# A change to a kernel

A Trainium2 kernel in Tile. Each change is traced through the code before it is run; then its result is given, and at the end why.

## The inputs

The reference program's inputs, by name, type and shape:

~~~text
L0_attn_a_x: float32 [2, 2048, 512]
L0_attn_a_W_rvk: float32 [1536, 512]
L0_attn_a_W_out: float32 [512, 512]
L0_attn_a_time_decay: float32 [512]
L0_attn_a_time_first: float32 [512]
L0_attn_b_in_proj_w: float32 [2048, 512]
L0_attn_b_conv_w: float32 [1024, 1, 4]
L0_attn_b_conv_b: float32 [1024]
L0_attn_b_x_proj_w: float32 [160, 1024]
L0_attn_b_dt_proj_w: float32 [1024, 128]
L0_attn_b_dt_proj_b: float32 [1024]
L0_attn_b_A_log: float32 [1024, 16]
L0_attn_b_D_param: float32 [1024]
L0_attn_b_out_proj_w: float32 [512, 1024]
L0_ffn_lut: float32 [16]
L0_ffn_gate_idx: int32 [1376, 512]
L0_ffn_up_idx: int32 [1376, 512]
L0_ffn_down_idx: int32 [512, 1376]
~~~

## The kernel

This version passes the check below.

~~~python
from contextlib import ExitStack
import concourse.bass as bass
import concourse.tile as tile
from concourse import mybir
from concourse.masks import make_identity
from concourse._compat import with_exitstack
F32 = mybir.dt.float32
I32 = mybir.dt.int32
AF = mybir.ActivationFunctionType
ALU = mybir.AluOpType
PSUM = bass.MemoryType.PSUM
DRAM = bass.MemoryType.DRAM
P = 128
NTOK = 4096
SEQ = 2048
C = 512
KC = C // P
FF = 1376
NF = (FF + P - 1) // P
NLUT = 16
DI = 1024
ND = DI // P
NS = 16
RK = 128
KCONV = 4
EPS = 1e-5
TA = 512
TB = 256
SLOTS = 32
NQ = NS // 4
TINY = 1e27
HUGE = 1e30
def rows(i):
    return min(P, FF - i * P)
class Line:
    def __init__(self):
        self.items = []
    def at(self, t, fn, *args):
        self.items.append((t, len(self.items), fn, args))
    def emit(self):
        for _, _, fn, args in sorted(self.items, key=lambda item: item[:2]):
            fn(*args)
@with_exitstack
def block_kernel(ctx: ExitStack, tc: tile.TileContext, a: dict, out: bass.AP):
    nc = tc.nc
    V, S, G, PE = nc.vector, nc.scalar, nc.gpsimd, nc.tensor
    const = ctx.enter_context(tc.tile_pool(name="const", bufs=1))
    dram = ctx.enter_context(tc.tile_pool(name="dram", bufs=1, space=DRAM))
    ident = const.tile([P, P], F32, name="ident")
    make_identity(nc, ident)
    mhalf = const.tile([P, 4], F32, name="mhalf")
    G.memset(mhalf, -0.5)
    lut = const.tile([P, NLUT], F32, name="lut")
    nc.sync.dma_start(lut, a["lut"].partition_broadcast(P))
    wff = [dram.tile([P, 3 * C], F32, name=f"wff{i}") for i in range(NF)]
    x1d = [dram.tile([TA, C], F32, name=f"x1d{i}") for i in range(NTOK // TA)]
    with ExitStack() as pa:
        wpool = pa.enter_context(tc.tile_pool(name="a_w", bufs=1))
        xp = pa.enter_context(tc.tile_pool(name="a_x", bufs=2))
        xnp = pa.enter_context(tc.tile_pool(name="a_xn", bufs=2))
        small = pa.enter_context(tc.tile_pool(name="a_small", bufs=2))
        carp = pa.enter_context(tc.tile_pool(name="a_car", bufs=2))
        wk = pa.enter_context(tc.tile_pool(name="a_wk", bufs=11))
        lp = pa.enter_context(tc.tile_pool(name="a_lut", bufs=1))
        mmp = pa.enter_context(tc.tile_pool(name="a_mm", bufs=5, space=PSUM))
        lkp = pa.enter_context(tc.tile_pool(name="a_lk", bufs=3, space=PSUM))
        wcol = wpool.tile([P, KC], F32, name="wcol")
        ucol = wpool.tile([P, KC], F32, name="ucol")
        nc.sync.dma_start(wcol, a["time_decay"])
        nc.sync.dma_start(ucol, a["time_first"])
        S.activation(wcol, wcol, AF.Exp)
        V.tensor_scalar(wcol, wcol, -1.0, None, ALU.mult)
        wu = wpool.tile([P, KC], F32, name="wu")
        nwu = wpool.tile([P, KC], F32, name="nwu")
        V.tensor_tensor(wu, wcol, ucol, ALU.add)
        V.tensor_scalar(nwu, wu, -1.0, None, ALU.mult)
        wrvk = wpool.tile([P, KC, 3 * C], F32, name="wrvk")
        wout = wpool.tile([P, KC, C], F32, name="wout")
        first = xp.tile([P, TA // P, C], F32, tag="x", name="x")
        nc.sync.dma_start(first, a["x"][:TA, :].rearrange("(j p) c -> p j c", p=P))
        for k in range(KC):
            nc.sync.dma_start(wrvk[:, k, :], a["w_rvk"][k * P : (k + 1) * P, :])
        nc.sync.dma_start(wout, a["w_out"].rearrange("(k p) d -> p k d", p=P))
        poly = wpool.tile([P, NLUT], I32, name="poly")
        V.tensor_copy(poly, lut.bitcast(I32))
        for k in range(4):
            half = poly.rearrange("p (a t b) -> p a t b", t=2, b=1 << k)
            V.tensor_tensor(half[:, :, 1, :], half[:, :, 1, :], half[:, :, 0, :], ALU.bitwise_xor)
        AA = dict(k=-1.258, r=-0.633, v=-0.836, head=-1.029, sig=-0.383, top=-0.977, e1=-0.75,
                  e2=-0.62, state=-0.495, vb=-0.271, car=-0.075, num=0.253, den=0.229, rec=0.247,
                  y=0.413, x=-3.46, stats=-3.029, stat=0.083, each=0.062, copy=0.119, fmul=0.867,
                  opened=-3.355, mean=-2.71, scale=-2.177, turn=-2.106, out=3.964, outs=0.02,
                  add=0.188, bits=(-3.02, 29.13), marks=(-4.09, 10.75), ahead=0.503, ff=(11.44,
                  31.66), ffln=10.705, fgate=0.559, fdown=2.36, times=0.284)
        NBITS = 8
        line = Line()
        def run(steps):
            next(steps, None)
        def spread(t, n):
            return [t[0] + (t[1] - t[0]) * (i + 0.5) / n for i in range(n)]
        def lookup(i):
            def it(name, bufs=1):
                return lp.tile([P, 3 * C], I32, tag=name, name=name, bufs=bufs)
            ix = it("m3")
            nc.sync.dma_start(ix, a["idx"][i])
            yield
            m = []
            for k in range(4):
                m.append(ix if k == 3 else it(f"m{k}"))
                V.tensor_scalar(m[k], ix, 31 - k, 31, ALU.logical_shift_left,
                                ALU.arith_shift_right)
                yield
            m01 = it("m01")
            V.tensor_tensor(m01, m[0], m[1], ALU.bitwise_and)
            yield
            t = it("t", 2)
            for hi in (3, 2, 1, 0):
                c = [poly[:, 4 * hi + n : 4 * hi + n + 1] for n in range(4)]
                to = t if hi == 3 else it("g")
                V.tensor_scalar(to, m[0], c[1], c[0], ALU.bitwise_and, ALU.bitwise_xor)
                yield
                V.scalar_tensor_tensor(to, m[1], c[2], to, ALU.bitwise_and, ALU.bitwise_xor)
                yield
                V.scalar_tensor_tensor(to, m01, c[3], to, ALU.bitwise_and, ALU.bitwise_xor)
                yield
                if hi == 1:
                    V.tensor_tensor(to, to, m[2], ALU.bitwise_and)
                    yield
                if hi < 3:
                    V.tensor_tensor(t, t, to, ALU.bitwise_xor)
                    yield
                if hi > 1:
                    V.tensor_tensor(t, t, m[5 - hi], ALU.bitwise_and)
                    yield
            nc.sync.dma_start(wff[i], t.bitcast(F32))
        BF16 = mybir.dt.bfloat16
        rest = wpool.tile([P, NLUT], F32, name="rest")
        wide = wpool.tile([P, NLUT], F32, name="wide")
        V.tensor_copy(rest, lut)
        pieces = wpool.tile([P, 3, NLUT, P], BF16, name="pieces")
        for q in range(3):
            piece = wpool.tile([P, NLUT], BF16, name=f"piece{q}")
            V.tensor_copy(piece, rest)
            V.tensor_copy(wide, piece)
            V.tensor_tensor(rest, rest, wide, ALU.subtract)
            for j in range(NLUT):
                S.activation(pieces[:, q, j, :], ident, AF.Copy, scale=wide[:, j : j + 1])
        def lookup_pe(i, times):
            box = {}
            def load():
                ix = lp.tile([P, 3 * C], I32, tag="ix", name="ix", bufs=2)
                nc.sync.dma_start(ix, a["idx"][i])
                box["ix"] = ix
            def cast():
                box["ixb"] = lp.tile([P, 3 * C], BF16, tag="ixb", name="ixb", bufs=1)
                S.copy(box["ixb"], box["ix"])
            def mark(j):
                box[j] = lp.tile([P, 3 * C], BF16, tag="one", name="one", bufs=3)
                V.tensor_scalar(box[j], box["ixb"], float(j), None, ALU.is_equal)
            def add(j):
                if j == 0:
                    box["w"] = [lkp.tile([P, C], F32, tag="lk", name="lk") for _ in range(3)]
                for q in range(3):
                    for b in range(3):
                        PE.matmul(box["w"][b], lhsT=pieces[:, q, j, :], rhs=box[j][:, b * C : (b + 1) * C],
                                  start=(j == 0 and q == 0), stop=(j == NLUT - 1 and q == 2))
            def take():
                t = lp.tile([P, 3 * C], I32, tag="t", name="t", bufs=2)
                for b in range(3):
                    S.copy(t.bitcast(F32)[:, b * C : (b + 1) * C], box["w"][b])
                nc.sync.dma_start(wff[i], t.bitcast(F32))
            line.at(times[0] - 1.0, load)
            line.at(times[0] - AA["ahead"] - 0.03, cast)
            for j in range(NLUT):
                line.at(times[j] - AA["ahead"], mark, j)
                line.at(times[j], add, j)
            line.at(times[-1] + 0.03, take)
        def layernorm(t, n, rows_of, box):
            def stats(j):
                if j == 0:
                    box["st"] = small.tile([P, n, 6], F32, tag=f"st{n}", name="st")
                    box["mv"] = small.tile([P, n, 2], F32, tag=f"mv{n}", name="mv")
                V.bn_stats(box["st"][:, j, :], rows_of(j))
                V.bn_aggr(box["mv"][:, j, :], box["st"][:, j, :])
            def mean():
                mv = box["mv"]
                rs = box["rs"] = small.tile([P, n, 1], F32, tag=f"rs{n}", name="rs")
                nm = box["nm"] = small.tile([P, n, 1], F32, tag=f"nm{n}", name="nm")
                G.tensor_scalar(rs, mv[:, :, 1:2], EPS, None, ALU.add)
                G.tensor_tensor(rs[:, :, 0], rs[:, :, 0], mhalf[:, :n], ALU.pow)
                G.tensor_tensor(nm, rs, mv[:, :, 0:1], ALU.mult)
                G.tensor_scalar(nm, nm, -1.0, None, ALU.mult)
            def scale(j):
                box["xn", j] = xnp.tile([P, C], F32, tag="xn", name="xn")
                S.activation(box["xn", j], rows_of(j), AF.Identity, bias=box["nm"][:, j, :],
                             scale=box["rs"][:, j, :])
            def turn(j):
                tr = box["tr", j] = mmp.tile([P, KC, P], F32, tag="mm", name="tr")
                for k in range(KC):
                    PE.transpose(tr[:, k, :], box["xn", j][:, k * P : (k + 1) * P], ident)
            def copy(j):
                S.copy(box["xnT"][:, :, j * P : (j + 1) * P], box["tr", j])
            line.at(t + AA["mean"], mean)
            for j in range(n):
                d = AA["each"] * j
                line.at(t + AA["stats"] + AA["stat"] * j, stats, j)
                line.at(t + AA["scale"] + d, scale, j)
                line.at(t + AA["turn"] + d, turn, j)
                line.at(t + AA["turn"] + d + AA["copy"], copy, j)
        def feed_forward(order, times):
            nj = TB // P
            x1 = x1d[0][:TB, :].rearrange("(j p) c -> p j c", p=P)
            box, ws, gus, hs = {}, {}, {}, {}
            def load():
                box["x"] = lp.tile([P, nj, C], F32, tag="fx", name="fx")
                nc.sync.dma_start(box["x"], x1)
                box["xnT"] = lp.tile([P, KC, TB], F32, tag="fT", name="fT")
            def fetch(n):
                w = lp.tile([P, 3 * C], I32, tag="ix", name="w", bufs=2).bitcast(F32)
                nc.sync.dma_start(w, wff[order[n]])
                ws[n] = w
            def gate(n):
                m = rows(order[n])
                if n == 0:
                    box["po"] = [lkp.tile([P, C], F32, tag="lk", name="po") for _ in range(nj)]
                gus[n] = lkp.tile([P, 2, TB], F32, tag="lk", name="gu")
                for d in range(2):
                    wd = ws[n][:, d * C : (d + 1) * C].rearrange("p (k f) -> p k f", k=KC)
                    for k in range(KC):
                        PE.matmul(gus[n][:m, d, :], lhsT=wd[:, k, :m], rhs=box["xnT"][:, k, :],
                                  start=(k == 0), stop=(k == KC - 1))
            def unit(n):
                m = rows(order[n])
                h = hs[n] = lp.tile([P, TB], F32, tag="fh", name="fh", bufs=2)
                S.activation(h[:m], gus[n][:m, 0, :], AF.Silu)
            def mul(n):
                m = rows(order[n])
                V.tensor_tensor(hs[n][:m], hs[n][:m], gus[n][:m, 1, :], ALU.mult)
            def down(n):
                m = rows(order[n])
                for j in range(nj):
                    PE.matmul(box["po"][j], lhsT=hs[n][:m, j * P : (j + 1) * P],
                              rhs=ws[n][:m, 2 * C :], start=(n == 0), stop=(n == NF - 1))
            def close():
                for j in range(nj):
                    V.tensor_tensor(box["x"][:, j, :], box["x"][:, j, :], box["po"][j], ALU.add)
                nc.sync.dma_start(x1, box["x"])
            line.at(AA["ffln"] + AA["stats"] - 0.5, load)
            layernorm(AA["ffln"], nj, lambda j: box["x"][:, j, :], box)
            for n, t in enumerate(times):
                line.at(t - 0.8, fetch, n)
                line.at(t, gate, n)
                line.at(t + AA["fgate"], unit, n)
                line.at(t + AA["fmul"], mul, n)
                line.at(t + AA["fdown"], down, n)
            line.at(times[-1] + AA["fdown"] + 0.1, close)
        def chunk(ci, t):
            box = {"nxt": {}}
            cars[ci] = box
            def load():
                box["x"] = xp.tile([P, TA // P, C], F32, tag="x", name="x")
                nc.sync.dma_start(
                    box["x"], a["x"][ci * TA : (ci + 1) * TA, :].rearrange("(j p) c -> p j c", p=P)
                )
            def open_():
                box["xnT"] = xp.tile([P, KC, TA], F32, tag="xnT", name="xnT")
            def out_(j):
                po = box["po", j] = mmp.tile([P, C], F32, tag="mm", name="po")
                for k in range(KC):
                    PE.matmul(po, lhsT=box["yT"][:, k, j * P : (j + 1) * P], rhs=wout[:, k, :],
                              start=(k == 0), stop=(k == KC - 1))
            def add(j):
                V.tensor_tensor(box["x"][:, j, :], box["x"][:, j, :], box["po", j], ALU.add)
                if j == TA // P - 1:
                    nc.sync.dma_start(x1d[ci].rearrange("(j p) c -> p j c", p=P), box["x"])
            if ci:
                line.at(t + AA["x"], load)
            else:
                box["x"] = first
            line.at(t + AA["opened"], open_)
            layernorm(t, TA // P, lambda j: box["x"][:, j, :], box)
            for c in range(KC):
                block(ci, c, t + c, box)
            for j in range(TA // P):
                line.at(t + AA["out"] + AA["outs"] * j, out_, j)
                line.at(t + AA["out"] + AA["outs"] * j + AA["add"], add, j)
        def block(ci, c, t, chunk):
            old, new = slice(0, TA), slice(1, TA + 1)
            w1 = wcol[:, c : c + 1]
            box = {}
            def proj(which):
                ps = box[which] = mmp.tile([P, TA], F32, tag="mm", name="ps")
                lo = which * C + c * P
                for k in range(KC):
                    PE.matmul(ps, lhsT=wrvk[:, k, lo : lo + P], rhs=chunk["xnT"][:, k, :],
                              start=(k == 0), stop=(k == KC - 1))
            def tile_(name):
                box[name] = wk.tile([P, TA], F32, tag="wk", name=name)
                return box[name]
            def sig():
                S.activation(tile_("sig"), box[0], AF.Sigmoid)
            def head():
                st3 = box["st3"] = wk.tile([P, 3, TA + 1], F32, tag="opq", name="opq", bufs=2)
                box["o"], box["p"], box["q"] = (st3[:, d, :] for d in range(3))
                if ci % (SEQ // TA) == 0:
                    V.memset(st3[:, 0, 0:1], -1e38)
                    V.memset(st3[:, 1:3, 0], 0.0)
                else:
                    S.copy(st3[:, :, 0], cars[ci - 1]["nxt"][:, :, c])
            def top():
                o = box["o"]
                V.tensor_tensor_scan(o[:, new], w1.to_broadcast([P, TA]), box[2], o[:, 0:1],
                                     ALU.add, ALU.max)
                V.scalar_tensor_tensor(tile_("e"), o[:, old], w1, box[2], ALU.add, ALU.subtract)
            def weights():
                a2 = box["a2"] = mmp.tile([P, TA], F32, tag="mm", name="a2")
                b2, e = tile_("b2"), box["e"]
                S.activation(b2, e, AF.Relu)
                S.activation(b2, b2, AF.Exp, scale=-1.0)
                S.activation(a2, e, AF.Relu, scale=-1.0)
                S.activation(a2, a2, AF.Exp, scale=-1.0)
            def weights_y():
                bb, aa, e = tile_("bb"), tile_("aa"), box["e"]
                S.activation(bb, e, AF.Relu, bias=nwu[:, c : c + 1])
                S.activation(bb, bb, AF.Exp, scale=-1.0)
                S.activation(aa, e, AF.Relu, bias=wu[:, c : c + 1], scale=-1.0)
                S.activation(aa, aa, AF.Exp, scale=-1.0)
            def state():
                bv, p, q = tile_("bv"), box["p"], box["q"]
                V.tensor_tensor(bv, box["b2"], box[1], ALU.mult)
                V.tensor_tensor_scan(p[:, new], box["a2"], bv, p[:, 0:1], ALU.mult, ALU.add)
                V.tensor_tensor_scan(q[:, new], box["a2"], box["b2"], q[:, 0:1], ALU.mult, ALU.add)
            def vb():
                V.tensor_tensor(tile_("vb"), box["bb"], box[1], ALU.mult)
            def car():
                if c == 0:
                    chunk["nxt"] = carp.tile([P, 3, KC], F32, tag="car", name="car")
                S.copy(chunk["nxt"][:, :, c], box["st3"][:, :, TA])
            def den():
                d = tile_("d")
                G.tensor_tensor(d, box["aa"], box["q"][:, old], ALU.mult)
                G.tensor_tensor(d, d, box["bb"], ALU.add)
            def num():
                aa, vb = box["aa"], box["vb"]
                G.tensor_tensor(aa, aa, box["p"][:, old], ALU.mult)
                G.tensor_tensor(vb, aa, vb, ALU.add)
                G.tensor_tensor(vb, vb, box["sig"], ALU.mult)
            def rec():
                r, d2 = tile_("rec"), mmp.tile([P, TA], F32, tag="mm", name="d2")
                S.activation(r, box["d"], AF.Ln)
                S.copy(d2, box["d"])
                S.activation(r, r, AF.Exp, scale=-1.0)
                box["d2"] = d2
            def times_rec():
                G.tensor_tensor(box["vb"], box["vb"], box["rec"], ALU.mult)
            def y():
                if c == 0:
                    chunk["yT"] = xp.tile([P, KC, TA], F32, tag="yT", name="yT", bufs=1)
                d2 = box["d2"]
                V.scalar_tensor_tensor(d2, d2, -1.0, box["rec"], ALU.mult, ALU.mult)
                V.scalar_tensor_tensor(chunk["yT"][:, c, :], d2, 2.0, box["vb"], ALU.add, ALU.mult)
            for name, which in (("k", 2), ("r", 0), ("v", 1)):
                line.at(t + AA[name], proj, which)
            for name, fn in (("head", head), ("sig", sig), ("top", top), ("e1", weights), ("e2", weights_y),
                             ("state", state), ("vb", vb), ("car", car), ("num", num), ("den", den),
                             ("rec", rec), ("times", times_rec), ("y", y)):
                line.at(t + AA[name], fn)
        cars = {}
        for ci in range(NTOK // TA):
            chunk(ci, KC * ci)
        npe = NF - NBITS
        done = []
        pt = spread(AA["marks"], npe * NLUT)
        for i in range(npe):
            lookup_pe(i, pt[NLUT * i : NLUT * (i + 1)])
            done.append((pt[NLUT * (i + 1) - 1], i))
        NSTEP = 23
        bt = spread(AA["bits"], NBITS * NSTEP)
        for i in range(NBITS):
            steps, ts = lookup(npe + i), bt[NSTEP * i : NSTEP * (i + 1)]
            line.at(ts[0] - (0.35 if i == 0 else 8.5 * (bt[1] - bt[0])), run, steps)
            for t in ts + [ts[-1] + 0.001]:
                line.at(t, run, steps)
            done.append((ts[-1], npe + i))
        feed_forward([i for _, i in sorted(done)], spread(AA["ff"], NF))
        with tc.manual_schedule():
            line.emit()
    with ExitStack() as pb:
        NWS, LEAD = 18, 8.0
        wpool = pb.enter_context(tc.tile_pool(name="b_w", bufs=1))
        xp = pb.enter_context(tc.tile_pool(name="b_x", bufs=8))
        wsp = pb.enter_context(tc.tile_pool(name="b_ws", bufs=NWS))
        tp = pb.enter_context(tc.tile_pool(name="b_T", bufs=4))
        hp = pb.enter_context(tc.tile_pool(name="b_h", bufs=7))
        up = pb.enter_context(tc.tile_pool(name="b_u", bufs=2))
        dp = pb.enter_context(tc.tile_pool(name="b_d", bufs=2))
        dbp = pb.enter_context(tc.tile_pool(name="b_db", bufs=6))
        accp = pb.enter_context(tc.tile_pool(name="b_acc", bufs=6))
        bcp = pb.enter_context(tc.tile_pool(name="b_bc", bufs=2))
        sgp = pb.enter_context(tc.tile_pool(name="b_sg", bufs=3))
        wk = pb.enter_context(tc.tile_pool(name="b_wk", bufs=2))
        small = pb.enter_context(tc.tile_pool(name="b_small", bufs=2))
        bcd_p = pb.enter_context(tc.tile_pool(name="b_bcd", bufs=2, space=DRAM))
        mmp = pb.enter_context(tc.tile_pool(name="b_mm", bufs=5, space=PSUM))
        dap = pb.enter_context(tc.tile_pool(name="b_dA", bufs=3, space=PSUM))
        cw = wpool.tile([P, ND, KCONV], F32, name="cw")
        cb = wpool.tile([P, ND], F32, name="cb")
        dtb = wpool.tile([P, ND], F32, name="dtb")
        dcol = wpool.tile([P, ND], F32, name="dcol")
        acol = wpool.tile([P, ND, NS], F32, name="acol")
        for tl, nm in ((cw, "conv_w"), (cb, "conv_b"), (dtb, "dt_b"), (dcol, "D"), (acol, "A_log")):
            nc.sync.dma_start(tl, a[nm])
        S.activation(acol, acol, AF.Exp)
        V.tensor_scalar(acol, acol, -1.0, -1.0 / TINY, ALU.mult, ALU.min)
        hst = wpool.tile([P, ND, NS], F32, name="hst")
        h0 = wpool.tile([P, ND, NS], F32, name="h0")
        G.memset(hst, 0.0)
        cst = wpool.tile([P, ND, KCONV - 1], F32, name="cst")
        wxp = wpool.tile([P, ND, RK + 2 * NS], F32, name="wxp")
        wdt = wpool.tile([P, DI], F32, name="wdt")
        nc.sync.dma_start(wxp, a["x_proj"].rearrange("(k p) d -> p k d", p=P))
        nc.sync.dma_start(wdt, a["dt_proj"])
        nchunk = NTOK // TB
        NJ = TB // P
        AT = dict(total=0.13, y=1.08, decay=1.1, grow=1.5, fold=2.75, gates=(2.59, 0.82, 24.96,
                  26.99), front=(6.05, 6.48, 7.41, 8.16), f2=(8.75, 8.93, 12.67, 14.17, 14.38,
                  16.88), f1=(21.88, 21.98, 24.35, 24.27, 29.8, 25.63), f2d=16.39, f1d=30.14,
                  x=11.42, step0=20.87, step1=9.48, step=2.56, exp=0.62, log=1.16, fix=2.12,
                  du=3.52, carry=3.52, zero=4.38, proj=2.49, frontln=3.04, f2ln=5.92, f1ln=18.95,
                  store=29.71, taps=1.03, conv=0.04, unit=1.86, add=0.6, silu=-0.29, hT=0.36,
                  scale=0.19, turn=0.82, g1ln=-5.01, g1=0.94, g1s=1.17, late=7.66, step1a=-5.72,
                  ahead=12.53, spread=2.01, gsilu=0.64)
        line = Line()
        xs = {}
        def mm(name="ps"):
            return mmp.tile([P, 2, TB], F32, tag="mm", name=name)
        class Stream:
            def __init__(self):
                self.wanted = []
            def piece(self, first, last, src):
                box = {}
                self.wanted.append((first, len(self.wanted), last, src, box))
                return box
            def lay(self):
                self.wanted.sort(key=lambda p: p[:2])
                free = []
                for n, (first, _, last, src, box) in enumerate(self.wanted):
                    t = first - LEAD
                    if n >= NWS:
                        t = max(t, max(free[: n - NWS + 1]) + 0.001)
                    assert t < first, (n, t, first)
                    free.append(last)
                    line.at(t, self.load, src, box)
            def load(self, src, box):
                box["w"] = wsp.tile([P, C], F32, tag="w", name="w")
                nc.sync.dma_start(box["w"], src)
        stream = Stream()
        def load_x(ci):
            xs[ci] = []
            for j in range(NJ):
                x1 = xp.tile([P, C], F32, tag="x", name="x")
                r = (ci * TB + j * P) % TA
                nc.sync.dma_start(x1, x1d[(ci * TB + j * P) // TA][r : r + P, :])
                xs[ci].append(x1)
        def store_x(ci):
            for j in range(NJ):
                r = ci * TB + j * P
                nc.sync.dma_start(out[r : r + P, :], xs[ci][j])
            del xs[ci]
        def ln(t, ci, box):
            def stats():
                box["xnT"] = tp.tile([P, KC, TB], F32, tag="xnT", name="xnT")
                st = small.tile([P, NJ, 6], F32, tag="st", name="st")
                mv = small.tile([P, NJ, 2], F32, tag="mv", name="mv")
                rs = small.tile([P, NJ, 1], F32, tag="rs", name="rs")
                for j in range(NJ):
                    V.bn_stats(st[:, j, :], xs[ci][j])
                    V.bn_aggr(mv[:, j, :], st[:, j, :])
                G.tensor_scalar(rs, mv[:, :, 1:2], EPS, None, ALU.add)
                G.tensor_tensor(rs[:, :, 0], rs[:, :, 0], mhalf[:, :NJ], ALU.pow)
                nrs = small.tile([P, NJ, 1], F32, tag="nrs", name="nrs")
                G.tensor_scalar(nrs, rs, -1.0, None, ALU.mult)
                box["mv"], box["rs"], box["nrs"] = mv, rs, nrs
            def scale(j):
                box["xn", j] = wk.tile([P, C], F32, tag="xn", name="xn")
                nm = small.tile([P, 1], F32, tag=f"nm{j}", name="nm")
                S.activation(nm, box["mv"][:, j, 0:1], AF.Copy, scale=box["nrs"][:, j, :])
                S.activation(box["xn", j], xs[ci][j], AF.Identity, bias=nm, scale=box["rs"][:, j, :])
            def turn(j):
                tr = mmp.tile([P, KC, P], F32, tag="mm", name="tr")
                for k in range(KC):
                    PE.transpose(tr[:, k, :], box["xn", j][:, k * P : (k + 1) * P], ident)
                S.copy(box["xnT"][:, :, j * P : (j + 1) * P], tr)
            line.at(t, stats)
            for j in range(NJ):
                line.at(t + AT["scale"] + 0.1 * j, scale, j)
                line.at(t + AT["turn"] + 0.1 * j, turn, j)
        def residual(times, ci, lhsT, src):
            po, n = [], len(times)
            w = [stream.piece(t, t + 0.01, src(i)) for i, t in enumerate(times)]
            def first():
                for j in range(NJ):
                    po.append(mmp.tile([P, C], F32, tag="mm", name="po"))
            def one(i):
                lw = lhsT(i)
                m = lw.shape[0]
                for j in range(NJ):
                    PE.matmul(po[j], lhsT=lw[:, j * P : (j + 1) * P], rhs=w[i]["w"][:m],
                              start=(i == 0), stop=(i == n - 1))
            def add(j):
                V.tensor_tensor(xs[ci][j], xs[ci][j], po[j], ALU.add)
            line.at(times[0], first)
            for i, t in enumerate(times):
                line.at(t + 0.005, one, i)
            for j in range(NJ):
                line.at(times[-1] + 0.3 + AT["add"] + 0.15 * j, add, j)
        def feed_forward(t_ln, times, td, dtd, ci):
            box, hT, ps = {}, {}, {}
            ln(t_ln, ci, box)
            def product(w, m, to):
                w = w["w"].rearrange("p (k f) -> p k f", k=KC)
                for k in range(KC):
                    PE.matmul(to[:m], lhsT=w[:, k, :m], rhs=box["xnT"][:, k, :],
                              start=(k == 0), stop=(k == KC - 1))
            def half(i, j, w):
                if i + 1 < NF:
                    ps[i, j] = mm("pgu"[j : j + 2])
                    for n in range(2):
                        product(w[n], P, ps[i, j][:, n, :])
                else:
                    if j == 0:
                        ps[i, 0] = ps[i, 1] = mm()
                    product(w[0], rows(i), ps[i, j][:, j, :])
            def gate(i):
                h = hp.tile([P, 2, TB], F32, tag="hT", name="hT")
                hT[i], hT[i + 1] = h[: rows(i), 0, :], h[:, 1, :]
                if i + 1 < NF:
                    S.activation(h, ps[i, 0], AF.Silu)
                else:
                    m = rows(i)
                    S.activation(h[:m, 0, :], ps[i, 0][:m, 0, :], AF.Silu)
                ps[i, "h"] = h
            def close(i):
                h = ps[i, "h"]
                if i + 1 < NF:
                    V.tensor_tensor(h, h, ps[i, 1], ALU.mult)
                else:
                    m = rows(i)
                    V.tensor_tensor(h[:m, 0, :], h[:m, 0, :], ps[i, 0][:m, 1, :], ALU.mult)
            for i, ti in zip(range(0, NF, 2), times):
                d = 0.65 if i + 1 < NF else 0.3
                for j in range(2):
                    tj = ti + d * j
                    w = [stream.piece(tj, tj + 0.01, wff[i + n][:, j * C : (j + 1) * C])
                         for n in range(min(2, NF - i))]
                    line.at(tj + 0.005, half, i, j, w)
                line.at(ti + d + AT["silu"], gate, i)
                line.at(ti + 2 * d + AT["hT"], close, i)
            residual([td + dtd * i for i in range(NF)], ci, lambda i: hT[i], lambda i: wff[i][:, 2 * C :])
        def front(t_ln, times, tx, ci, box):
            ln(t_ln, ci, box)
            xin, ps = {}, {}
            def product(cp, w):
                ps[cp] = mm()
                for j in range(2):
                    wj = w[j]["w"].rearrange("p (k f) -> p k f", k=KC)
                    for k in range(KC):
                        PE.matmul(ps[cp][:, j, :], lhsT=wj[:, k, :], rhs=box["xnT"][:, k, :],
                                  start=(k == 0), stop=(k == KC - 1))
            def copy(cp):
                two = slice(2 * cp, 2 * cp + 2)
                x = xin[cp] = wk.tile([P, 2, TB + KCONV - 1], F32, tag="xin", name="xin")
                if ci % (SEQ // TB) == 0:
                    G.memset(x[:, :, : KCONV - 1], 0.0)
                else:
                    S.copy(x[:, :, : KCONV - 1], cst[:, two, :])
                S.copy(x[:, :, KCONV - 1 :], ps[cp])
                S.copy(cst[:, two, :], x[:, :, TB:])
                for j in range(2):
                    c = 2 * cp + j
                    S.activation(ps[cp][:, j, :], ps[cp][:, j, :], AF.Identity,
                                 bias=cb[:, c : c + 1], scale=cw[:, c, KCONV - 1 : KCONV])
            def taps(cp, j):
                c = 2 * cp + j
                for i in range(KCONV - 1):
                    V.scalar_tensor_tensor(ps[cp][:, j, :], xin[cp][:, j, i : i + TB],
                                           cw[:, c, i : i + 1], ps[cp][:, j, :], ALU.mult, ALU.add)
            def unit(cp):
                if cp == 0:
                    box["u"] = up.tile([P, ND, TB], F32, tag="u", name="u")
                S.activation(box["u"][:, 2 * cp : 2 * cp + 2, :], ps[cp], AF.Silu)
            for cp, tp_ in enumerate(times):
                w = [stream.piece(tp_, tp_ + 0.01, a["in_proj"][2 * cp + j]) for j in range(2)]
                line.at(tp_ + 0.005, product, cp, w)
                line.at(tp_ + AT["conv"], copy, cp)
                for j in range(2):
                    line.at(tp_ + AT["taps"] + 0.35 * j, taps, cp, j)
                line.at(tp_ + AT["unit"], unit, cp)
            def x_product():
                p2 = mm()
                for j, (lo, m) in enumerate(((0, RK), (RK, 2 * NS))):
                    for c in range(ND):
                        PE.matmul(p2[:m, j, :], lhsT=wxp[:, c, lo : lo + m], rhs=box["u"][:, c, :],
                                  start=(c == 0), stop=(c == ND - 1))
                bcs = wk.tile([2 * NS, TB], F32, tag="bcs", name="bcs", bufs=1)
                S.copy(bcs, p2[: 2 * NS, 1, :])
                box["dtl"] = wk.tile([P, TB], F32, tag="dtl", name="dtl")
                S.copy(box["dtl"], p2[:, 0, :])
                box["bcd"] = bcd_p.tile([2 * NS, TB], F32, tag="bcd", name="bcd")
                nc.sync.dma_start(box["bcd"], bcs)
            line.at(tx, x_product)
        def step_size(t, box, half):
            ps, w1, lt = {}, {}, {}
            def product(q):
                if q == 0:
                    box["dl", half] = dp.tile([P, 4, TB], F32, tag="dl", name="dl")
                    box["du", half] = dp.tile([P, 4, TB], F32, tag="du", name="du")
                dl = box["dl", half]
                ps[q] = mm()
                for j in range(2):
                    c = 4 * half + 2 * q + j
                    PE.matmul(ps[q][:, j, :], lhsT=wdt[:, c * P : (c + 1) * P], rhs=box["dtl"],
                              start=True, stop=True)
                for j in range(2):
                    c = 4 * half + 2 * q + j
                    S.activation(dl[:, 2 * q + j, :], ps[q][:, j, :], AF.Relu, bias=dtb[:, c : c + 1])
                    S.activation(ps[q][:, j, :], ps[q][:, j, :], AF.Abs, bias=dtb[:, c : c + 1])
            def grow(q):
                S.activation(ps[q], ps[q], AF.Exp, scale=-1.0)
                w1[q] = wk.tile([P, 2, TB], F32, tag="w1", name="w1")
                S.activation(w1[q], ps[q], AF.Identity, bias=1.0)
            def log(q):
                lt[q] = wk.tile([P, 2, TB], F32, tag="lt", name="lt")
                S.activation(lt[q], w1[q], AF.Ln)
            def correct(q):
                V.scalar_tensor_tensor(ps[q], w1[q], 1.0, ps[q], ALU.subtract, ALU.subtract)
                V.tensor_tensor(lt[q], lt[q], ps[q], ALU.subtract)
            def close(q):
                two = slice(2 * q, 2 * q + 2)
                dl, du = box["dl", half], box["du", half]
                G.tensor_tensor(dl[:, two, :], dl[:, two, :], lt[q], ALU.add)
                G.tensor_tensor(du[:, two, :], dl[:, two, :],
                                box["u"][:, 4 * half + 2 * q : 4 * half + 2 * q + 2, :], ALU.mult)
            def carry(q):
                for j in range(2):
                    c = 4 * half + 2 * q + j
                    S.activation(h0[:, c, :], acol[:, c, :], AF.Exp,
                                 scale=box["dl", half][:, 2 * q + j, 0:1])
            def cut(q):
                c = 4 * half + 2 * q
                G.tensor_tensor(h0[:, c : c + 2, :], h0[:, c : c + 2, :], hst[:, c : c + 2, :], ALU.mult)
                G.memset(box["dl", half][:, 2 * q : 2 * q + 2, 0:1], HUGE)
            for q in range(2):
                tq = t + AT["step"] * q
                line.at(tq, product, q)
                line.at(tq + AT["exp"], grow, q)
                line.at(tq + AT["log"], log, q)
                line.at(tq + AT["fix"], correct, q)
                line.at(tq + AT["du"], close, q)
                line.at(tq + AT["carry"], carry, q)
                line.at(tq + AT["zero"], cut, q)
        def scan(t, gates, ci, box):
            y, sg, bs, cs, db, wi, acc = {}, {}, {}, {}, {}, {}, {}
            def load(half, q):
                for w, to in ((0, bs), (1, cs)):
                    b = to[half, q] = bcp.tile([P, 4, TB], F32, tag=f"bc{w}", name=f"bc{w}")
                    r = w * NS + 4 * q
                    nc.sync.dma_start(b, box["bcd"][r : r + 4, :].partition_broadcast(P))
            def gate(cp, w):
                ps = mm()
                for j in range(2):
                    wj = w[j]["w"].rearrange("p (k f) -> p k f", k=KC)
                    for k in range(KC):
                        PE.matmul(ps[:, j, :], lhsT=wj[:, k, :], rhs=box["xnT"][:, k, :],
                                  start=(k == 0), stop=(k == KC - 1))
                wi[cp] = ps
            def unit(cp):
                sg[cp] = sgp.tile([P, 2, TB], F32, tag="sg", name="sg")
                S.activation(sg[cp], wi[cp], AF.Silu)
            def grow(half, q, c4):
                d = db[half, q, c4] = dbp.tile([P, 4, TB], F32, tag="db", name="db")
                G.tensor_tensor(d, box["du", half][:, c4, :].unsqueeze(1).to_broadcast([P, 4, TB]),
                                bs[half, q], ALU.mult)
                if ci % (SEQ // TB):
                    G.tensor_tensor(d[:, :, 0], d[:, :, 0],
                                    h0[:, 4 * half + c4, 4 * q : 4 * q + 4], ALU.add)
            def decay(half, q, c4, m):
                h = db[half, q, c4, m] = dap.tile([P, 2, TB], F32, tag="dA", name="h")
                for n in range(2):
                    col = 4 * q + 2 * m + n
                    S.activation(h[:, n, :], box["dl", half][:, c4, :], AF.Exp,
                                 scale=acol[:, 4 * half + c4, col : col + 1])
            def run(half, q, c4, m):
                h, d = db[half, q, c4, m], db[half, q, c4]
                two = slice(2 * m, 2 * m + 2)
                def flat(x):
                    return x.rearrange("p n t -> p (n t)")
                V.tensor_tensor_scan(flat(h), flat(h), flat(d[:, two, :]), 0.0, ALU.mult, ALU.add)
                V.tensor_tensor(d[:, two, :], h, cs[half, q][:, two, :], ALU.mult)
                c, col = 4 * half + c4, 4 * q + 2 * m
                V.tensor_copy(hst[:, c, col : col + 2], h[:, :, TB - 1])
            def fold(half, q, c4):
                if ci == nchunk - 1:
                    return
                d, k = db[half, q, c4], (2 * half + c4 // 2, q // 2)
                G.tensor_tensor(d[:, 0:2, :], d[:, 0:2, :], d[:, 2:4, :], ALU.add)
                if q % 2 == 0 and c4 % 2 == 0:
                    acc[k] = accp.tile([P, 2, TB], F32, tag="acc", name="acc")
                to = acc[k][:, c4 % 2, :]
                if q % 2:
                    G.tensor_tensor(d[:, 0, :], d[:, 0, :], to, ALU.add)
                G.tensor_tensor(to, d[:, 0, :], d[:, 1, :], ALU.add)
            def spread(half, q, c4):
                c = 4 * half + c4
                if q == 0 and c % 2 == 0:
                    y[c // 2] = mm("y")
                for n in range(4):
                    PE.matmul(y[c // 2][:, c % 2, :], lhsT=ident, rhs=db[half, q, c4][:, n, :],
                              start=(q == 0 and n == 0 and c % 2 == 0),
                              stop=(q == NQ - 1 and n == 3 and c % 2 == 1), skip_group_check=True)
            def total(cp):
                if ci == nchunk - 1:
                    return
                y[cp] = mm("y")
                for j in range(2):
                    c = 2 * cp + j
                    S.activation(y[cp][:, j, :], box["u"][:, c, :], AF.Copy, scale=dcol[:, c : c + 1])
            def close(cp):
                if ci == nchunk - 1:
                    for j in range(2):
                        c = 2 * cp + j
                        V.scalar_tensor_tensor(y[cp][:, j, :], box["u"][:, c, :], dcol[:, c : c + 1],
                                               y[cp][:, j, :], ALU.mult, ALU.add)
                else:
                    for n in range(2):
                        V.tensor_tensor(y[cp], y[cp], acc[cp, n], ALU.add)
                V.tensor_tensor(box["u"][:, 2 * cp : 2 * cp + 2, :], sg[cp], y[cp], ALU.mult)
            for half in range(2):
                th = t + half * SLOTS / 2
                for cp in (2 * half, 2 * half + 1):
                    tg = gates[cp]
                    w = [stream.piece(tg, tg + 0.01, a["in_proj"][ND + 2 * cp + j]) for j in range(2)]
                    line.at(tg + 0.005, gate, cp, w)
                    line.at(tg + AT["gsilu"], unit, cp)
                    line.at(th + SLOTS / 2 + AT["total"] + 2.0 * (cp % 2), total, cp)
                    line.at(th + SLOTS / 2 + AT["y"] + 2.0 * (cp % 2), close, cp)
                for q in range(NQ):
                    line.at(th + 4 * q - 4.0, load, half, q)
                    for c4 in range(4):
                        s, k = th + 4 * q + c4, (half, q, c4)
                        line.at(s - AT["grow"], grow, *k)
                        for m in range(2):
                            line.at(s - AT["decay"] + 0.5 * m, decay, *k, m)
                            line.at(s + 0.5 * m, run, *k, m)
                        line.at(s + AT["fold"], fold, *k)
                        if ci == nchunk - 1:
                            line.at(s + AT["spread"], spread, *k)
        def project(times, ci, box):
            residual(times, ci, lambda c: box["u"][:, c, :],
                     lambda c: a["out_proj"][c * P : (c + 1) * P, :])
        boxes = {}
        for w in range(-1, nchunk + 1):
            t = SLOTS * w
            if 0 <= w < nchunk:
                scan(t, [t + g - 3.0 * (w == 0 and g < 5) for g in AT["gates"]], w, boxes[w])
                step_size(t + (AT["step1"] if w > 0 else AT["step1a"]), boxes[w], 1)
            if w > 0:
                early = AT["ahead"] if w == nchunk else 0.0
                project([t + AT["proj"] + 0.32 * i - early * (i < ND // 2) for i in range(ND)], w - 1,
                        boxes[w - 1])
                feed_forward(t + AT["f2ln"], [t + f for f in AT["f2"]], t + AT["f2d"], 0.33, w - 1)
                line.at(t + AT["store"], store_x, w - 1)
            if w == 0:
                line.at(t + AT["g1ln"] - 1.0, load_x, 1)
                feed_forward(t + AT["g1ln"], [t + AT["g1"] + AT["g1s"] * i for i in range(6)],
                             t + AT["g1"] + 5.5 * AT["g1s"], 0.33, 1)
            if -1 <= w < nchunk - 1:
                boxes[w + 1] = {}
                late = AT["late"] if w == 0 else 0.0
                front(t + AT["frontln"] + 1.15 * late, [t + f + late for f in AT["front"]], t + AT["x"] + late, w + 1,
                      boxes[w + 1])
                step_size(t + AT["step0"], boxes[w + 1], 0)
            if w == -1:
                line.at(t + AT["frontln"] - 3.0, load_x, 0)
            if w >= 0 and w + 2 < nchunk:
                line.at(t + 18.0, load_x, w + 2)
                feed_forward(t + AT["f1ln"], [t + f for f in AT["f1"]], t + AT["f1d"], 0.33, w + 2)
        stream.lay()
        with tc.manual_schedule():
            line.emit()
def kernel(**inputs):
    import numpy as np
    import concourse.bacc as bacc
    from concourse.bass_utils import run_bass_kernel_spmd
    def get(name):
        return np.asarray(inputs[name])
    def slices(v, n):
        v = np.pad(v, ((0, 0), (0, n * P - v.shape[1])))
        v = v.reshape(v.shape[0] // P, P, n, P).transpose(2, 1, 0, 3)
        return v.reshape(n, P, -1)
    def cols(v):
        v = v.reshape(v.shape[0] // P, P, *v.shape[1:])
        return np.swapaxes(v, 0, 1)
    x = get("L0_attn_a_x")
    arrays = {
        "x": x.reshape(NTOK, C),
        "w_rvk": get("L0_attn_a_W_rvk").T,
        "w_out": get("L0_attn_a_W_out").T,
        "time_decay": cols(get("L0_attn_a_time_decay")),
        "time_first": cols(get("L0_attn_a_time_first")),
        "in_proj": slices(get("L0_attn_b_in_proj_w").T, 2 * ND),
        "conv_w": cols(get("L0_attn_b_conv_w").reshape(DI, KCONV)),
        "conv_b": cols(get("L0_attn_b_conv_b")),
        "x_proj": get("L0_attn_b_x_proj_w").T,
        "dt_proj": get("L0_attn_b_dt_proj_w").T,
        "dt_b": cols(get("L0_attn_b_dt_proj_b")),
        "A_log": cols(get("L0_attn_b_A_log")),
        "D": cols(get("L0_attn_b_D_param")),
        "out_proj": get("L0_attn_b_out_proj_w").T,
        "lut": get("L0_ffn_lut").reshape(1, NLUT),
        "idx": np.concatenate(
            [slices(get("L0_ffn_gate_idx").T, NF), slices(get("L0_ffn_up_idx").T, NF),
             np.pad(get("L0_ffn_down_idx").T, ((0, NF * P - FF), (0, 0))).reshape(NF, P, C)],
            axis=2,
        ),
    }
    nc = bacc.Bacc("TRN2", target_bir_lowering=False, num_devices=1)
    given, args = {}, {}
    for name, v in arrays.items():
        v = np.ascontiguousarray(v)
        given[f"in_{name}"] = v
        args[name] = nc.dram_tensor(
            f"in_{name}", v.shape, mybir.dt.from_np(v.dtype), kind="ExternalInput"
        ).ap()
    out = nc.dram_tensor("out_x", (NTOK, C), F32, kind="ExternalOutput").ap()
    with tile.TileContext(nc) as tc:
        block_kernel(tc, args, out)
    r = run_bass_kernel_spmd(nc, [given], core_ids=[0])
    return r.results[0]["out_x"].reshape(x.shape)
~~~

## The check

Each version is built for the chip and then run in the instruction-level simulator with its race detector on. The run must end, and the outputs must be finite and agree with the reference within bounds. A version can fail by a data race, a semaphore race, a deadlock, NaN or inf, wrong values, a read of memory that it has not written, or a refusal by the build. The simulator fills memory that was never written with NaN and refuses most reads of bytes that still belong to an earlier tile. Tile gives a tile its slot at its first write; tiles of one tag take their slots in the order in which the code first writes them, while other ready work may be reordered; a deadlock over slots is found when the kernel is built. The race detector takes semaphore waits and drains, with what follows from them, as order. Queue order serves between TensorE's matmuls and transposes, except in the row-tile case below; on another engine it does not order a compute instruction's write after an earlier compute instruction's read, whatever the distance. It also counts as data races, when nothing orders them, two engines on one PSUM bank and 32-partition quadrant, reads included; two matmuls from different row tiles of one tiling mode into one bank and quadrant; and two Pool instructions in which different Q7 cores both read or both write the same 16 partitions, the cores being counted from each operand's start partition. A wait on an engine's compute instruction covers its earlier compute instructions. Most reads of SBUF or PSUM bytes last written under another tensor's name are refused, padding included.

## Change 1, to the kernel above

~~~diff
--- before.py
+++ after.py
@@ -401,8 +401,8 @@
         wk = pb.enter_context(tc.tile_pool(name="b_wk", bufs=2))
         small = pb.enter_context(tc.tile_pool(name="b_small", bufs=2))
         bcd_p = pb.enter_context(tc.tile_pool(name="b_bcd", bufs=2, space=DRAM))
-        mmp = pb.enter_context(tc.tile_pool(name="b_mm", bufs=5, space=PSUM))
-        dap = pb.enter_context(tc.tile_pool(name="b_dA", bufs=3, space=PSUM))
+        mmp = pb.enter_context(tc.tile_pool(name="b_mm", bufs=4, space=PSUM))
+        dap = pb.enter_context(tc.tile_pool(name="b_dA", bufs=2, space=PSUM))
         cw = wpool.tile([P, ND, KCONV], F32, name="cw")
         cb = wpool.tile([P, ND], F32, name="cb")
         dtb = wpool.tile([P, ND], F32, name="dtb")
@@ -429,7 +429,7 @@
                   du=3.52, carry=3.52, zero=4.38, proj=2.49, frontln=3.04, f2ln=5.92, f1ln=18.95,
                   store=29.71, taps=1.03, conv=0.04, unit=1.86, add=0.6, silu=-0.29, hT=0.36,
                   scale=0.19, turn=0.82, g1ln=-5.01, g1=0.94, g1s=1.17, late=7.66, step1a=-5.72,
-                  ahead=12.53, spread=2.01, gsilu=0.64)
+                  ahead=12.53, gsilu=0.64)
         line = Line()
         xs = {}
         def mm(name="ps"):
@@ -685,55 +685,38 @@
                     G.tensor_tensor(d[:, :, 0], d[:, :, 0],
                                     h0[:, 4 * half + c4, 4 * q : 4 * q + 4], ALU.add)
             def decay(half, q, c4, m):
-                h = db[half, q, c4, m] = dap.tile([P, 2, TB], F32, tag="dA", name="h")
-                for n in range(2):
-                    col = 4 * q + 2 * m + n
+                if m == 0:
+                    db[half, q, c4, "h"] = dap.tile([P, 4, TB], F32, tag="dA", name="h")
+                h = db[half, q, c4, "h"]
+                for n in (2 * m, 2 * m + 1):
+                    col = 4 * q + n
                     S.activation(h[:, n, :], box["dl", half][:, c4, :], AF.Exp,
                                  scale=acol[:, 4 * half + c4, col : col + 1])
-            def run(half, q, c4, m):
-                h, d = db[half, q, c4, m], db[half, q, c4]
-                two = slice(2 * m, 2 * m + 2)
+            def run(half, q, c4):
+                h, d = db[half, q, c4, "h"], db[half, q, c4]
                 def flat(x):
                     return x.rearrange("p n t -> p (n t)")
-                V.tensor_tensor_scan(flat(h), flat(h), flat(d[:, two, :]), 0.0, ALU.mult, ALU.add)
-                V.tensor_tensor(d[:, two, :], h, cs[half, q][:, two, :], ALU.mult)
-                c, col = 4 * half + c4, 4 * q + 2 * m
-                V.tensor_copy(hst[:, c, col : col + 2], h[:, :, TB - 1])
+                V.tensor_tensor_scan(flat(h), flat(h), flat(d), 0.0, ALU.mult, ALU.add)
+                V.tensor_tensor(d, h, cs[half, q], ALU.mult)
+                V.tensor_copy(hst[:, 4 * half + c4, 4 * q : 4 * q + 4], h[:, :, TB - 1])
             def fold(half, q, c4):
-                if ci == nchunk - 1:
-                    return
                 d, k = db[half, q, c4], (2 * half + c4 // 2, q // 2)
-                G.tensor_tensor(d[:, 0:2, :], d[:, 0:2, :], d[:, 2:4, :], ALU.add)
+                first = V if q == NQ - 1 or ci == nchunk - 1 else G
+                first.tensor_tensor(d[:, 0:2, :], d[:, 0:2, :], d[:, 2:4, :], ALU.add)
                 if q % 2 == 0 and c4 % 2 == 0:
                     acc[k] = accp.tile([P, 2, TB], F32, tag="acc", name="acc")
                 to = acc[k][:, c4 % 2, :]
                 if q % 2:
                     G.tensor_tensor(d[:, 0, :], d[:, 0, :], to, ALU.add)
                 G.tensor_tensor(to, d[:, 0, :], d[:, 1, :], ALU.add)
-            def spread(half, q, c4):
-                c = 4 * half + c4
-                if q == 0 and c % 2 == 0:
-                    y[c // 2] = mm("y")
-                for n in range(4):
-                    PE.matmul(y[c // 2][:, c % 2, :], lhsT=ident, rhs=db[half, q, c4][:, n, :],
-                              start=(q == 0 and n == 0 and c % 2 == 0),
-                              stop=(q == NQ - 1 and n == 3 and c % 2 == 1), skip_group_check=True)
             def total(cp):
-                if ci == nchunk - 1:
-                    return
                 y[cp] = mm("y")
                 for j in range(2):
                     c = 2 * cp + j
                     S.activation(y[cp][:, j, :], box["u"][:, c, :], AF.Copy, scale=dcol[:, c : c + 1])
             def close(cp):
-                if ci == nchunk - 1:
-                    for j in range(2):
-                        c = 2 * cp + j
-                        V.scalar_tensor_tensor(y[cp][:, j, :], box["u"][:, c, :], dcol[:, c : c + 1],
-                                               y[cp][:, j, :], ALU.mult, ALU.add)
-                else:
-                    for n in range(2):
-                        V.tensor_tensor(y[cp], y[cp], acc[cp, n], ALU.add)
+                for n in range(2):
+                    V.tensor_tensor(y[cp], y[cp], acc[cp, n], ALU.add)
                 V.tensor_tensor(box["u"][:, 2 * cp : 2 * cp + 2, :], sg[cp], y[cp], ALU.mult)
             for half in range(2):
                 th = t + half * SLOTS / 2
@@ -751,10 +734,8 @@
                         line.at(s - AT["grow"], grow, *k)
                         for m in range(2):
                             line.at(s - AT["decay"] + 0.5 * m, decay, *k, m)
-                            line.at(s + 0.5 * m, run, *k, m)
+                        line.at(s, run, *k)
                         line.at(s + AT["fold"], fold, *k)
-                        if ci == nchunk - 1:
-                            line.at(s + AT["spread"], spread, *k)
         def project(times, ci, box):
             residual(times, ci, lambda c: box["u"][:, c, :],
                      lambda c: a["out_proj"][c * P : (c + 1) * P, :])
~~~

### Trace

1. The diff, in order.
 - Pools: `b_mm` goes from 5 to 4 buffers and `b_dA` from 3 to 2.
 - `AT` loses `spread`.
 - `decay`: one `[P, 4, TB]` tile per (half, q, c4), made at m == 0 and kept under the key "h".
 - `run`: one call per (half, q, c4), covering four states, with a 1024-element scan, one multiply and one copy of four columns into `hst`.
 - `fold`: now also runs in the last chunk; its first add moves to VectorE when q == 3 or in the last chunk.
 - `spread` (matmul sums through `ident`) is removed; `total` and `close` lose their last-chunk branches.
 - Schedule lines: `run` once at s, and no `spread`.

2. PSUM space. A `mm` tile is 2·256·4 = 2048 bytes, one bank, so four buffers take 4 banks. A dA tile is 4·256·4 = 4096 bytes, two banks, so two buffers take 4. The total is 8 banks, exactly the memory. SBUF pools do not change.

3. Does an instruction over two banks stand? Each `decay` activation writes `h[:, n, :]`, 1 KiB inside one bank. The scan reads and writes `flat(h)`, 4 KiB contiguous per partition. The Trainium skill's PSUM and SBUF pages limit a single matmul output to a bank, and report VectorE PSUM reads and writes that step into the next bank of the same partition; the advanced page states that one instruction may read several banks. The scan has one PSUM input (`h`) and one SBUF input (`d`); the multiply has `h` and `cs`; the copy has only `h`. The limit of one PSUM tensor input holds.

4. Does one scan over four states leak state between them? `cut` sets `box["dl", half][:, 2 * q : 2 * q + 2, 0:1]` to 1e30, and `acol` is at most -1/1e27, so the exponent at t = 0 is at most -1000 and the decay is 0. Each segment of 256 therefore restarts from `d[:, n, 0]`, to which `grow` adds `h0`. Order in the half-1 case: `cut(1)` at 9.48 + 2.56 + 4.38 = 16.42, `grow` for c4 = 2 at 16.5, its `decay` at 16.9. This closes.

5. Is `h` fully written before `run`? For slot s, m = 0 at s - 1.1 writes n = 0, 1; m = 1 at s - 0.6 writes n = 2, 3; `run` is at s. The column is `4 * q + n`, equal to the former `4 * q + 2 * m + n`. The `hst` write covers 4q..4q+3, shape [P, 4] on both sides. Moving the upper pair from s + 0.5 to s could overtake a reader of the old `hst`: `cut(1)` reads c = 6, 7 at 16.42 and `run` writes c = 6 at 18; `cut(0)` reads c = 4, 5 at 13.86 and the write is at 16. Half 0 is read at 25.25 and 27.81, after its runs end at 15 and before 32. No reader is overtaken.

6. dA slots. A tile lives from s - 1.1 to s; the next begins at s - 0.1. Two are live in that gap and the third begins at s + 0.9, after the first's last reader. Two buffers suffice in emission order.

7. Do four `mm` slots deadlock? A cycle needs a fifth tile written before a release that is laid later in the line. Steady window, lifetimes by line time:
 - 0 to 2.5: the earlier `f1` residual holds two until 2.34 and 2.49, y 0.13–1.08, gate 0.825–1.46: four at most.
 - 2.495 to 3.23: `project` two, y 2.13–3.08, gate 2.595–3.23: four. The residual's last add at 2.49 precedes 2.495.
 - 3.86, 3.96: two plus a transient `tr`.
 - 6.055 to 8.34: three front tiles at most; at 6.74 two plus `tr`.
 - 8.935 to 9.11: front cp2 and cp3, two f2 gate tiles: four.
 - 9.585 to 10.02: front cp3, u, step, u: four.
 - 11.42 to 16.1: at most three.
 - 16.885 to 17.08: y, two residual tiles, the last f2 tile: four.
 - 18.13 to 20.74: three.
 - 21.885 to 24.7: step plus two, three.

8. The rest of the window: at 25.005 step q1 (until 25.55), u, gate and u make four; the last f1 tile begins at 25.635, after step ends at 25.55 and gate at 25.605. From 30.145 two residual tiles plus one make three.

9. Odd windows. At w = 0 the late front starts at 13.715, 14.145, 15.075, 15.825 and each lives 1.855, so three overlap at most; y at 16.13 meets cp2 and cp3, three. The extra feed-forward has one or two tiles at a time until its residual pair at 7.38. Its gates are moved to about -0.4 and -2.2. At w = 16 the early `project` pair opens at 21.96 of window 15, where only two gates and two y tiles join. Four is never exceeded, so in emission order every new tile has a free slot behind only earlier instructions.

10. `fold` in the last chunk. `acc[k]` is made at q even, c4 even, and written for both `c4 % 2`. For half 0 the last folds are at 15.75 (cp 0) and 17.75 (cp 1), and `close` is at 17.08 and 19.08. Live acc tiles: four per half; the next half's first is at 18.75, after cp 0 released two, and the next at 20.75, after cp 1 released two. Six buffers cover it. `d` lives s - 1.5 to s + 2.75, five at once against six buffers.

11. The VectorE add `d[:, 0:2, :]` + `d[:, 2:4, :]`: both SBUF inputs start at partition 0, so the quadrant hang does not apply; the output coincides exactly with the first input. Its order against the GpSimd adds that read `d[:, 0, :]` crosses engines, and Tile makes those waits from accesses.

12. Removed matmuls: `y` in the last chunk is now written by `total`, in both halves of the tile, before `close` reads it. The sum is the same one that the other fifteen chunks form. No `AT["spread"]` use remains; the first phase's `spread` is a separate function. `stream` times are untouched, so its assert sees the same numbers.

13. Weighing. No fault was met. The riskiest new access is the `mm` ring at four buffers, closed by the counts in steps 7 to 9; next is the two-bank scan, closed by step 3, with `h` filled by the two `decay` calls. The remaining doubt is a slot count misread by one, or a builder rule on two-bank tiles. The forecast is a pass.

Verdict before the run: it passes the check (chance of passing: 88 in 100).

### Result

The version passed the check.

## Why change 1 passed

A near version deadlocked:

~~~text
DeadlockException: Deadlock detected!
Tile ps_24244 (needed by I-24245, InstMatmult from kernel.py::674) is waiting for a slot of tag 'mm' of pool 'b_mm' (bufs=4); all of that tag's slots are held by po_24185, po_24186, y_24101, y_24155.
Tile db_24303 (needed by I-24304, InstTensorTensor from kernel.py::682) is waiting for a slot of tag 'db' (without tag= or offset=, a tile's tag is its name) of pool 'b_db' (bufs=6); all of that tag's slots are held by db_24179, db_24200, db_24219, db_24238, db_24262, db_24279.
[cut]
~~~

From that version to this one (the hunks that bear on the fault; 2 others are left out):

~~~diff
--- before.py
+++ after.py
@@ -711,15 +710,5 @@
                     G.tensor_tensor(d[:, 0, :], d[:, 0, :], to, ALU.add)
                 G.tensor_tensor(to, d[:, 0, :], d[:, 1, :], ALU.add)
-            def spread(half, q, c4):
-                c = 4 * half + c4
-                if q == 0 and c % 2 == 0:
-                    y[c // 2] = mm("y")
-                for n in range(4):
-                    PE.matmul(y[c // 2][:, c % 2, :], lhsT=ident, rhs=db[half, q, c4][:, n, :],
-                              start=(q == 0 and n == 0 and c % 2 == 0),
-                              stop=(q == NQ - 1 and n == 3 and c % 2 == 1), skip_group_check=True)
             def total(cp):
-                if ci == nchunk - 1:
-                    return
                 y[cp] = mm("y")
                 for j in range(2):
@@ -727,12 +716,6 @@
                     S.activation(y[cp][:, j, :], box["u"][:, c, :], AF.Copy, scale=dcol[:, c : c + 1])
             def close(cp):
-                if ci == nchunk - 1:
-                    for j in range(2):
-                        c = 2 * cp + j
-                        V.scalar_tensor_tensor(y[cp][:, j, :], box["u"][:, c, :], dcol[:, c : c + 1],
-                                               y[cp][:, j, :], ALU.mult, ALU.add)
-                else:
-                    for n in range(2):
-                        V.tensor_tensor(y[cp], y[cp], acc[cp, n], ALU.add)
+                for n in range(2):
+                    V.tensor_tensor(y[cp], y[cp], acc[cp, n], ALU.add)
                 V.tensor_tensor(box["u"][:, 2 * cp : 2 * cp + 2, :], sg[cp], y[cp], ALU.mult)
             for half in range(2):
@@ -754,6 +737,4 @@
                         line.at(s, run, *k)
                         line.at(s + AT["fold"], fold, *k)
-                        if ci == nchunk - 1:
-                            line.at(s + AT["spread"], spread, *k)
         def project(times, ci, box):
             residual(times, ci, lambda c: box["u"][:, c, :],
~~~

The place most likely to break is the `b_mm` ring, cut from 5 slots to 4, in the last chunk's second half. The early `project` pair opens at 21.96 and is released only by its adds near 37.63 and 37.78. The gates at 24.965 and 26.995 therefore need a third slot.

In this version `total` makes each `y` at 32.13 and 34.13, and `close` ends it 0.95 later. `fold` keeps the partial sums in SBUF `acc` tiles, so at most three `mm` tiles are live while the early `project` pair is open.

The near version kept `spread`. It wrote `y[2]` at 18.01 and `y[3]` at 20.01 and held both until `close` at 33.08 and 35.08. Two `po` and two `y` fill all four slots, and the gate at 24.965 finds none. The message names those holders, `po_24185, po_24186, y_24101, y_24155`, and the waiting `ps_24244`. That the two `y` are `y[2]` and `y[3]` is likely, from the order and spacing of the ids.

The six held `db` tiles likely follow: the `spread` matmuls that would read them stand behind the blocked gate matmul.

The rule is Tile's slots: a tile takes one at its first write, given by the check, and waits while all of its tag's slots are held, given by the message. In the earlier kernel `bufs=5` left the gate a fifth slot.

The trace in hindsight. No conclusion is false here. One number in step 8 is slightly off: the gate ends at 24.96 + 0.64 = 25.60, not 25.605, which is still before 25.635. Step 9 decided it: the early `project` pair at 21.96 is joined by two gates and two `y` tiles, which come one at a time, so three slots are used. Step 12 gives the reason, since `y` is written by `total` just before `close`. The recount of steps 7 and 8 also gives a peak of four, at 0.825, 2.595, 8.935, 9.585, 16.885 and 25.005. Step 13's doubts, a slot miscounted by one or a builder rule on two-bank tiles, are settled for the build and simulator; a chip run was not run.

To carry over. When a PSUM ring is cut by a slot, recount live tiles at the ends of the schedule as well as in the steady window, above all where an accumulator or a residual pair is opened early and closed late.
